# Post-norm block: tanh state-space recurrence, then a gated SiLU feed-forward

A Trainium2 kernel in raw Bass, and a series of changes to it. Each change is traced through the code, then its result is given.

The sequence is cut into 32 blocks of 16 steps by 8 batch rows. The tensor engine adds `A_T` times the previous tanh output into one of two `pre` banks, ScalarE applies tanh into a half of `h`, and the pair of `z_ready` and `h_ready` carries this chain step by step. Between chain steps the tensor engine prepares the next block's bank and runs the output projection, the transpose and the feed-forward matmuls of earlier blocks. The vector engine does both layer norms, the copies out of PSUM and the gating product, with `dve_step` ordering its dependent instructions. GpSimd copies the blocks of `x_sb` in turn into the two halves of `x_blk`, and the sync engine stores the two halves of `y`; counting semaphores guard the buffers that engines share and reuse.

## The reference

~~~python
import numpy as np
import jax
import jax.numpy as jnp
def _softmax(x, axis=-1):
    return jax.nn.softmax(x, axis=axis)
def _gelu(x):
    return jax.nn.gelu(x, approximate=True)
def _silu(x):
    return jax.nn.silu(x)
def _sigmoid(x):
    return jax.nn.sigmoid(x)
def _layernorm(x, axis=-1, eps=1e-05):
    m = jnp.mean(x, axis=axis, keepdims=True)
    v = jnp.var(x, axis=axis, keepdims=True)
    return (x - m) / jnp.sqrt(v + eps)
def _scatter_add(tgt, idx, src, axis=0):
    return tgt.at[idx].add(src)
def _segment_sum(src, seg, n):
    return jax.ops.segment_sum(src, seg, n)
kernel_name = 'mk_seq_postln_d1_jaxref_r8_d81b5e'
def setup_inputs(seed: int=0):
    np.random.seed(seed)
    _w = jnp.asarray
    def _L0_attn_setup():
        import jax, jax.numpy as jnp
        import numpy as np
        D_MODEL = 128
        D_STATE = 128
        BATCH = 8
        SEQ = 512
        key = jax.random.key(seed)
        ks = jax.random.split(key, 10)
        s = 0.1
        return {'x': jax.random.normal(ks[0], (BATCH, SEQ, D_MODEL), dtype=jnp.float32), 'Wi': jax.random.normal(ks[1], (D_STATE, D_MODEL), dtype=jnp.float32) * 0.02, 'bi': jnp.zeros((D_STATE,), dtype=jnp.float32), 'Ws': jax.random.normal(ks[2], (D_STATE, D_MODEL), dtype=jnp.float32) * 0.02, 'bs': jnp.zeros((D_STATE,), dtype=jnp.float32), 'Wo': jax.random.normal(ks[3], (D_MODEL, D_STATE), dtype=jnp.float32) * 0.02, 'bo': jnp.zeros((D_MODEL,), dtype=jnp.float32), 'A': jax.random.normal(ks[4], (D_STATE, D_STATE), dtype=jnp.float32) * s, 'B': jax.random.normal(ks[5], (D_STATE, D_STATE), dtype=jnp.float32) * s, 'C': jax.random.normal(ks[6], (D_STATE, D_STATE), dtype=jnp.float32) * s}
    _L0_attn_in = _L0_attn_setup()
    def _L0_ffn_setup():
        import jax, jax.numpy as jnp
        import numpy as np
        DIM = 128
        HIDDEN = 384
        SCALE = 1.0 / 127.0
        def _dequant(w_int, dtype):
            return w_int.astype(dtype) * jnp.asarray(SCALE, dtype)
        key = jax.random.key(seed)
        k_x, k_g, k_u, k_d = jax.random.split(key, 4)
        x = jax.random.normal(k_x, (4, 256, DIM), dtype=jnp.float32)
        w_gate = jax.random.randint(k_g, (HIDDEN, DIM), -127, 128, dtype=jnp.int32)
        w_up = jax.random.randint(k_u, (HIDDEN, DIM), -127, 128, dtype=jnp.int32)
        w_down = jax.random.randint(k_d, (DIM, HIDDEN), -127, 128, dtype=jnp.int32)
        return {'x': x, 'w_gate': w_gate, 'w_up': w_up, 'w_down': w_down}
    _L0_ffn_in = _L0_ffn_setup()
    _d = {'L0_attn_x': _L0_attn_in['x'], 'L0_attn_Wi': _L0_attn_in['Wi'], 'L0_attn_bi': _L0_attn_in['bi'], 'L0_attn_Ws': _L0_attn_in['Ws'], 'L0_attn_bs': _L0_attn_in['bs'], 'L0_attn_Wo': _L0_attn_in['Wo'], 'L0_attn_bo': _L0_attn_in['bo'], 'L0_attn_A': _L0_attn_in['A'], 'L0_attn_B': _L0_attn_in['B'], 'L0_attn_C': _L0_attn_in['C'], 'L0_ffn_w_gate': _L0_ffn_in['w_gate'], 'L0_ffn_w_up': _L0_ffn_in['w_up'], 'L0_ffn_w_down': _L0_ffn_in['w_down']}
    _x0 = _d['L0_attn_x']
    _d['L0_attn_x'] = jax.random.normal(jax.random.fold_in(jax.random.key(seed), 1), (8, 512, 128), dtype=_x0.dtype)
    del _x0
    return _d
def reference(L0_attn_x, L0_attn_Wi, L0_attn_bi, L0_attn_Ws, L0_attn_bs, L0_attn_Wo, L0_attn_bo, L0_attn_A, L0_attn_B, L0_attn_C, L0_ffn_w_gate, L0_ffn_w_up, L0_ffn_w_down):
    def _L0_attn_ref(x, Wi, bi, Ws, bs, Wo, bo, A, B, C):
        import jax, jax.numpy as jnp
        import numpy as np
        D_MODEL = 128
        D_STATE = 128
        BATCH = 8
        SEQ = 512
        u = jnp.einsum('bsd,nd->bsn', x, Wi) + bi
        sp = jnp.einsum('bsd,nd->bsn', x, Ws) + bs
        def step(state, inp):
            u_t, sp_t = inp
            state = jnp.tanh(state @ A.T + u_t @ B.T) + sp_t
            y_t = state @ C.T
            return (state, y_t)
        state0 = jnp.zeros((x.shape[0], A.shape[0]), dtype=x.dtype)
        _, ys = jax.lax.scan(step, state0, (u.transpose(1, 0, 2), sp.transpose(1, 0, 2)))
        ys = ys.transpose(1, 0, 2)
        out = jnp.einsum('bsn,dn->bsd', ys, Wo) + bo
        return out
    def _L0_ffn_ref(x, w_gate, w_up, w_down):
        import jax, jax.numpy as jnp
        import numpy as np
        DIM = 128
        HIDDEN = 384
        SCALE = 1.0 / 127.0
        def _dequant(w_int, dtype):
            return w_int.astype(dtype) * jnp.asarray(SCALE, dtype)
        wg = _dequant(w_gate, x.dtype)
        wu = _dequant(w_up, x.dtype)
        wd = _dequant(w_down, x.dtype)
        gate = jnp.einsum('bsd,hd->bsh', x, wg)
        up = jnp.einsum('bsd,hd->bsh', x, wu)
        h = jax.nn.silu(gate) * up
        return jnp.einsum('bsh,dh->bsd', h, wd)
    x = L0_attn_x
    x = _layernorm(x + _L0_attn_ref(x, L0_attn_Wi, L0_attn_bi, L0_attn_Ws, L0_attn_bs, L0_attn_Wo, L0_attn_bo, L0_attn_A, L0_attn_B, L0_attn_C), axis=-1)
    x = _layernorm(x + _L0_ffn_ref(x, L0_ffn_w_gate, L0_ffn_w_up, L0_ffn_w_down), axis=-1)
    return x
_drawn_inputs = setup_inputs
def setup_inputs(seed=0):
    import zlib
    import numpy as np
    out = dict(_drawn_inputs(seed))
    spreads = {'L0_attn_bi': (0.0, 0.1), 'L0_attn_bs': (0.0, 0.1), 'L0_attn_bo': (0.0, 0.1)}
    factors = {}
    for name, (base, spread) in spreads.items():
        noise = np.random.default_rng([zlib.crc32(name.encode()), seed]).standard_normal(out[name].shape)
        drawn = base * np.exp(spread * noise) if base else spread * noise
        out[name] = jnp.asarray(drawn.astype(out[name].dtype))
    for name, factor in factors.items():
        out[name] = (out[name] * factor).astype(out[name].dtype)
    return out
~~~

## The kernel

This version passes the check below.

~~~python
import concourse.bass as bass
from concourse import mybir
from contextlib import ExitStack
BATCH, SEQ, D, HIDDEN = 8, 512, 128, 384
STEPS = 16
BLK = STEPS * BATCH
NBLK = SEQ // STEPS
HT = HIDDEN // D
EPS = 1e-5
SCALE = 1.0 / 127.0
RSQRT_MAGIC = 0x5F3759DF - 0x40000000 - 0x00400000
NEWTON = 3
FILL = 512
X_CHUNKS = [(0, 256), (256, 1024), (1024, 4096)]
def post_ln_recurrent_block(nc, x_t, w_chain, w_out, bo_row, w_gate_up, w_down, out):
    fp32, int32 = mybir.dt.float32, mybir.dt.int32
    ALU = mybir.AluOpType
    TANH = mybir.ActivationFunctionType.Tanh
    ctx = ExitStack()
    with ctx:
        def sb(name, shape, dt=fp32):
            return ctx.enter_context(nc.sbuf_tensor(name, shape, dt))
        def bank(name):
            return ctx.enter_context(nc.psum_tensor(name, [128, 512], fp32))
        def sem(name):
            return ctx.enter_context(nc.semaphore(name))
        x_sb = sb("x_sb", [D, SEQ * BATCH])
        wc = sb("wc", [D, 4 * D + 2])
        A_T, B_T, Wi, Ws = (wc[:, i * D:(i + 1) * D] for i in range(4))
        bs_col, bi_col = wc[:, 4 * D:4 * D + 1], wc[:, 4 * D + 1:4 * D + 2]
        wo = sb("wo", [D, 2 * D])
        C, Wo_T = wo[:, 0:D], wo[:, D:2 * D]
        bo_sb = sb("bo_sb", [1, D])
        wgu_int = sb("wgu_int", [D, 2 * HIDDEN], int32)
        wd_int = sb("wd_int", [D, HT * D], int32)
        wgu = sb("wgu", [D, 2 * HIDDEN])
        wd = sb("wd", [D, HT * D])
        prev_x_T = sb("prev_x_T", [D, 2 * D])
        AWs_T, BWi_T = prev_x_T[:, 0:D], prev_x_T[:, D:2 * D]
        WoC_T = sb("WoC_T", [D, D])
        mix_x_T = sb("mix_x_T", [D, D])
        bias_rows = sb("bias_rows", [1, 3 * D])
        Abs_row, Bbi_row, z_bias = (bias_rows[0:1, i * D:(i + 1) * D] for i in range(3))
        out_bias = sb("out_bias", [BLK, D])
        bs_wide = sb("bs_wide", [D, BLK])
        ones = sb("ones", [128, BLK])
        warm = sb("warm", [128, 512], mybir.dt.bfloat16)
        ident = sb("ident", [128, 128])
        x_blk = sb("x_blk", [D, 2, BLK])
        h = sb("h", [D, 2, BLK])
        v1 = sb("v1", [BLK, D])
        x1 = sb("x1", [BLK, 2, D])
        x1_T = sb("x1_T", [D, BLK])
        th = sb("th", [D, HT, BLK])
        gt = sb("gt", [D, HT, BLK])
        hid = sb("hid", [D, HT, BLK])
        v2 = sb("v2", [BLK, D])
        y = sb("y", [BLK, 2, D])
        stats = sb("stats", [BLK, 2, 6])
        mv = sb("mv", [BLK, 2, 2])
        rs = sb("rs", [BLK, 2, 3])
        pre = [bank("pre_even"), bank("pre_odd")]
        mix_ps, x1T_ps, gate_ps, up_ps, down_ps = (
            bank(n) for n in ("mix_ps", "x1T_ps", "gate_ps", "up_ps", "down_ps"))
        setup_ps = bank("setup_ps")
        wc_loaded, wo_loaded, ffn_loaded = sem("wc_loaded"), sem("wo_loaded"), sem("ffn_loaded")
        x_loaded = [sem(f"x_loaded{i}") for i in range(len(X_CHUNKS))]
        consts_ready = sem("consts_ready")
        products = sem("products")
        folded = sem("folded")
        weights_ready = sem("weights_ready")
        x_blk_ready = sem("x_blk_ready")
        x_blk_used = sem("x_blk_used")
        z_ready = sem("z_ready")
        h_ready = sem("h_ready")
        mix_ready, mix_taken = sem("mix_ready"), sem("mix_taken")
        x1_ready = sem("x1_ready")
        x1T_ready, x1T_copied = sem("x1T_ready"), sem("x1T_copied")
        gate_ready, up_ready = sem("gate_ready"), sem("up_ready")
        th_ready = sem("th_ready")
        hid_ready = sem("hid_ready")
        down_ready, down_taken = sem("down_ready"), sem("down_taken")
        y_ready = sem("y_ready")
        y_stored = [sem("y_stored_even"), sem("y_stored_odd")]
        dve_step = sem("dve_step")
        LAST = NBLK - 1
        block = ctx.enter_context(nc.Block())
        @block.sync
        def _(sp):
            sp.dma_start(wc[:], w_chain[:, :]).then_inc(wc_loaded, 16)
            for i in (1, 2):
                a, b = X_CHUNKS[i]
                sp.dma_start(x_sb[:, a:b], x_t[:, a:b]).then_inc(x_loaded[i], 16)
            def store(k, parity):
                sp.wait_ge(y_ready, k + 1)
                sp.dma_start(out[bass.ds(k * BLK, BLK), :], y[:, parity, :]).then_inc(y_stored[parity], 16)
            with nc.sync.Fori(0, NBLK // 2) as j:
                store(j * 2, 0)
                store(j * 2 + 1, 1)
            for parity in range(2):
                sp.wait_ge(y_stored[parity], 16 * (NBLK // 2))
        @block.gpsimd
        def _(pool):
            nc.gpsimd.memset(warm[:], 0.0)
            nc.gpsimd.memset(ones[:], 1.0).then_inc(consts_ready, 1)
            pool.wait_ge(consts_ready, 1)
            nc.gpsimd.affine_select(out=ident[:], in_=ones[:], compare_op=ALU.is_equal, fill=0.0,
                                    base=0, pattern=[[-1, 128]],
                                    channel_multiplier=1).then_inc(consts_ready, 1)
            def copy_x(k, parity, first=False):
                if not first:
                    pool.wait_ge(x_blk_used, k - 1)
                nc.gpsimd.tensor_copy(x_blk[:, parity, :],
                                      x_sb[:, bass.ds(k * BLK, BLK)]).then_inc(x_blk_ready, 1)
            pool.wait_ge(x_loaded[0], 16)
            copy_x(0, 0, first=True)
            copy_x(1, 1, first=True)
            pool.wait_ge(x_loaded[1], 16)
            pool.wait_ge(x_loaded[2], 16)
            with nc.gpsimd.Fori(1, NBLK // 2) as j:
                copy_x(j * 2, 0)
                copy_x(j * 2 + 1, 1)
        @block.scalar
        def _(act):
            a, b = X_CHUNKS[0]
            act.dma_start(x_sb[:, a:b], x_t[:, a:b]).then_inc(x_loaded[0], 16)
            act.dma_start(wo[:], w_out[:, :]).then_inc(wo_loaded, 16)
            act.dma_start(bo_sb[:], bo_row[:, :]).then_inc(wo_loaded, 16)
            act.dma_start(wgu_int[:], w_gate_up[:, :]).then_inc(ffn_loaded, 16)
            act.dma_start(wd_int[:], w_down[:, :]).then_inc(ffn_loaded, 16)
            def chain_tanh(k, i, parity):
                act.wait_ge(z_ready, k * STEPS + i + 1)
                nc.scalar.activation(h[:, parity, i * BATCH:(i + 1) * BATCH],
                                     pre[parity][:, i * BATCH:(i + 1) * BATCH],
                                     TANH).then_inc(h_ready, 1)
            def gate_tanh(k, j):
                act.wait_ge(gate_ready, k + 1)
                nc.scalar.activation(th[:, j, :], gate_ps[:, j * BLK:(j + 1) * BLK], TANH,
                                     scale=0.5).then_inc(th_ready, 1)
            def period(k, parity, ffn=True):
                for i in range(STEPS):
                    chain_tanh(k, i, parity)
                    if ffn and 11 <= i < 11 + HT:
                        gate_tanh(k - 1, i - 11)
            period(0, 0, ffn=False)
            period(1, 1)
            with nc.scalar.Fori(1, NBLK // 2 - 1) as j:
                period(j * 2, 0)
                period(j * 2 + 1, 1)
            period(LAST - 1, 0)
            period(LAST, 1)
            for j in range(HT):
                gate_tanh(LAST, j)
        @block.tensor
        def _(pe):
            mm = nc.tensor.matmul
            def chain_step(k, i, parity):
                at = i * BATCH
                rhs = h[:, parity, at - BATCH:at] if i else h[:, 1 - parity, BLK - BATCH:BLK]
                pe.wait_ge(h_ready, k * STEPS + i)
                mm(pre[parity][:, at:at + BATCH], A_T, rhs, start=False, stop=True,
                   skip_group_check=True).then_inc(z_ready, 1)
            def pre_x(k, parity):
                mm(pre[parity][:, 0:BLK], BWi_T, x_sb[:, bass.ds(k * BLK, BLK)],
                   start=True, stop=False, skip_group_check=True)
            def pre_prev_x(k, parity):
                mm(pre[parity][:, 0:BLK], AWs_T, x_sb[:, bass.ds(k * BLK - BATCH, BLK)],
                   start=False, stop=False, skip_group_check=True)
            def pre_bias(parity):
                mm(pre[parity][:, 0:BLK], z_bias, ones[0:1, :], start=False, stop=True,
                   skip_group_check=True)
            def mix_x(k, parity, first=False):
                if not first:
                    pe.wait_ge(mix_taken, k)
                pe.wait_ge(x_blk_ready, k + 1)
                mm(mix_ps[:, 0:D], x_blk[:, parity, :], mix_x_T[:], start=True,
                   stop=False).then_inc(x_blk_used, 1)
            def mix_h(parity):
                mm(mix_ps[:, 0:D], h[:, parity, :], WoC_T[:], start=False,
                   stop=True).then_inc(mix_ready, 1)
            def transpose_x1(k, parity):
                pe.wait_ge(x1_ready, k + 1)
                nc.tensor.transpose(x1T_ps[:, 0:BLK], x1[:, parity, :],
                                    ident[:]).then_inc(x1T_ready, 1)
            def gate(k, j):
                pe.wait_ge(x1T_copied, k + 1)
                last = mm(gate_ps[:, j * BLK:(j + 1) * BLK], wgu[:, j * D:(j + 1) * D], x1_T[:],
                          start=True, stop=True)
                if j == HT - 1:
                    last.then_inc(gate_ready, 1)
            def up(j):
                last = mm(up_ps[:, j * BLK:(j + 1) * BLK], wgu[:, HIDDEN + j * D:HIDDEN + (j + 1) * D],
                          x1_T[:], start=True, stop=True)
                if j == HT - 1:
                    last.then_inc(up_ready, 1)
            def down(k, j, first):
                if j == 0:
                    pe.wait_ge(hid_ready, k + 1)
                    if not first:
                        pe.wait_ge(down_taken, k)
                last = mm(down_ps[:, 0:D], hid[:, j, :], wd[:, j * D:(j + 1) * D],
                          start=(j == 0), stop=(j == HT - 1))
                if j == HT - 1:
                    last.then_inc(down_ready, 1)
            def period(k, parity, chain=True, mix=True, ffn_down=2, nxt=True):
                for i in range(STEPS):
                    if not (isinstance(k, int) and k == 0 and i == 0):
                        chain_step(k, i, parity)
                    if i == 0 and mix:
                        mix_h(1 - parity)
                    if 1 <= i <= HT and ffn_down:
                        down(k - 2, i - 1, ffn_down == 1)
                    if nxt and i == 4:
                        pre_x(k + 1, 1 - parity)
                    if nxt and i == 5:
                        pre_prev_x(k + 1, 1 - parity)
                    if nxt and i == 6:
                        pre_bias(1 - parity)
                    if mix and i == 7:
                        transpose_x1(k - 1, 1 - parity)
                    if mix and 8 <= i < 8 + HT:
                        gate(k - 1, i - 8)
                    if mix and 11 <= i < 11 + HT:
                        up(i - 11)
                    if i == STEPS - 1 and not (isinstance(k, int) and k == 0):
                        mix_x(k, parity)
                    mm(setup_ps[:,0:FILL], warm[:,0:128], warm[:,0:FILL], start=True, stop=True)
            pe.wait_ge(wc_loaded, 16)
            mm(setup_ps[:, 0:D], Wi, B_T, start=True, stop=True)
            mm(setup_ps[:, D:2 * D], Ws, A_T, start=True, stop=True).then_inc(products, 1)
            mm(mix_ps[0:1, 0:D], bs_col, A_T, start=True, stop=True)
            mm(mix_ps[0:1, D:2 * D], bi_col, B_T, start=True, stop=True).then_inc(products, 1)
            pe.wait_ge(folded, 1)
            pe.wait_ge(x_loaded[0], 16)
            mm(pre[0][:, 0:BLK], BWi_T, x_sb[:, 0:BLK], start=True, stop=False, skip_group_check=True)
            mm(pre[0][:, BATCH:BLK], AWs_T, x_sb[:, 0:BLK - BATCH], start=False, stop=False,
               skip_group_check=True)
            pe.wait_ge(folded, 3)
            pe.wait_ge(consts_ready, 2)
            mm(pre[0][:, BATCH:BLK], Abs_row, ones[0:1, 0:BLK - BATCH], start=False, stop=False,
               skip_group_check=True)
            mm(pre[0][:, 0:BLK], Bbi_row, ones[0:1, :], start=False, stop=True,
               skip_group_check=True).then_inc(z_ready, 1)
            chain_step(0, 1, 0)
            pe.wait_ge(wo_loaded, 32)
            mm(gate_ps[:, 0:D], C, Wo_T, start=True, stop=True).then_inc(products, 1)
            chain_step(0, 2, 0)
            chain_step(0, 3, 0)
            pe.wait_ge(folded, 4)
            mm(up_ps[:, 0:D], Ws, WoC_T[:], start=True, stop=True).then_inc(products, 1)
            chain_step(0, 4, 0)
            pre_x(1, 1)
            chain_step(0, 5, 0)
            pre_prev_x(1, 1)
            chain_step(0, 6, 0)
            pre_bias(1)
            chain_step(0, 7, 0)
            pe.wait_ge(folded, 5)
            mm(down_ps[:, 0:D], bs_wide[:], WoC_T[:], start=True, stop=False)
            chain_step(0, 8, 0)
            mm(down_ps[:, 0:D], ones[0:1, :], bo_sb[:], start=False, stop=True).then_inc(products, 1)
            for i in range(9, STEPS):
                chain_step(0, i, 0)
            pe.wait_ge(folded, 7)
            mix_x(0, 0, first=True)
            pe.wait_ge(x_loaded[1], 16)
            pe.wait_ge(x_loaded[2], 16)
            pe.wait_ge(weights_ready, 2)
            period(1, 1, ffn_down=0)
            period(2, 0, ffn_down=1)
            period(3, 1)
            with nc.tensor.Fori(2, NBLK // 2 - 1) as j:
                period(j * 2, 0)
                period(j * 2 + 1, 1)
            period(LAST - 1, 0)
            period(LAST, 1, nxt=False)
            pe.wait_ge(h_ready, SEQ)
            mix_h(1)
            for j in range(HT):
                down(LAST - 1, j, False)
            transpose_x1(LAST, 1)
            for j in range(HT):
                gate(LAST, j)
            for j in range(HT):
                up(j)
            for j in range(HT):
                down(LAST, j, False)
        @block.vector
        def _(dve):
            class Counter:
                at = 0
            def steps(base):
                Counter.at = base
            def then(ins):
                Counter.at = Counter.at + 1
                ins.then_inc(dve_step, 1)
                dve.wait_ge(dve_step, Counter.at)
            def layernorm(dst, v, n, done):
                then(nc.vector.bn_stats(stats[:, n, :], v))
                nc.vector.nop(nofuse=True)
                then(nc.vector.bn_aggr(mv[:, n, :], stats[:, n, :]))
                mean, var = mv[:, n, 0:1], mv[:, n, 1:2]
                nh, r, t = rs[:, n, 0:1], rs[:, n, 1:2], rs[:, n, 2:3]
                then(nc.vector.tensor_scalar(nh, var, EPS, -0.5, ALU.add, ALU.mult))
                then(nc.vector.tensor_scalar(r.bitcast(int32), nh.bitcast(int32), -0.5,
                                             float(RSQRT_MAGIC), ALU.mult, ALU.add))
                for _ in range(NEWTON):
                    then(nc.vector.tensor_scalar(t, r, r, nh, ALU.mult, ALU.mult))
                    then(nc.vector.tensor_scalar(r, t, 1.5, r, ALU.add, ALU.mult))
                nc.vector.tensor_scalar(dst, v, mean, r, ALU.subtract, ALU.mult).then_inc(done, 1)
            LN_OPS = 4 + 2 * NEWTON
            def norm1(k, parity):
                dve.wait_ge(mix_ready, k + 1)
                nc.vector.tensor_tensor(v1[:], mix_ps[:, 0:D], out_bias[:], ALU.add).then_inc(mix_taken, 1)
                dve.wait_ge(mix_taken, k + 1)
                layernorm(x1[:, parity, :], v1[:], 0, x1_ready)
            def copy_x1T(k):
                dve.wait_ge(x1T_ready, k + 1)
                nc.vector.tensor_copy(x1_T[:], x1T_ps[:, 0:BLK]).then_inc(x1T_copied, 1)
            def hidden(k):
                dve.wait_ge(th_ready, HT * (k + 1))
                then(nc.vector.scalar_tensor_tensor(out=gt[:], in0=th[:], scalar=1.0,
                                                    in1=gate_ps[:, 0:HT * BLK].rearrange("p (j n) -> p j n", j=HT),
                                                    op0=ALU.add, op1=ALU.mult))
                dve.wait_ge(up_ready, k + 1)
                nc.vector.tensor_tensor(hid[:], gt[:], up_ps[:, 0:HT * BLK].rearrange("p (j n) -> p j n", j=HT),
                                        ALU.mult).then_inc(hid_ready, 1)
            def norm2(k, parity, stored=None):
                dve.wait_ge(down_ready, k + 1)
                nc.vector.tensor_tensor(v2[:], down_ps[:, 0:D], x1[:, parity, :], ALU.add).then_inc(down_taken, 1)
                dve.wait_ge(down_taken, k + 1)
                if stored is not None:
                    dve.wait_ge(y_stored[parity], stored * 16)
                layernorm(y[:, parity, :], v2[:], 1, y_ready)
            dve.wait_ge(products, 1)
            nc.vector.tensor_copy(prev_x_T[:, D:2 * D], setup_ps[:, 0:D])
            nc.vector.tensor_copy(prev_x_T[:, 0:D], setup_ps[:, D:2 * D]).then_inc(folded, 1)
            dve.wait_ge(products, 2)
            nc.vector.tensor_copy(bias_rows[0:1, 0:2 * D], mix_ps[0:1, 0:2 * D]).then_inc(folded, 1)
            dve.wait_ge(folded, 2)
            nc.vector.tensor_tensor(z_bias, Abs_row, Bbi_row, ALU.add).then_inc(folded, 1)
            dve.wait_ge(products, 3)
            nc.vector.tensor_copy(WoC_T[:], gate_ps[:, 0:D]).then_inc(folded, 1)
            dve.wait_ge(consts_ready, 2)
            nc.vector.tensor_scalar(bs_wide[:], ones[:], bs_col, None, ALU.mult).then_inc(folded, 1)
            dve.wait_ge(products, 4)
            nc.vector.tensor_tensor(mix_x_T[:], ident[:], up_ps[:, 0:D], ALU.add).then_inc(folded, 1)
            dve.wait_ge(products, 5)
            nc.vector.tensor_copy(out_bias[:], down_ps[:, 0:D]).then_inc(folded, 1)
            dve.wait_ge(folded, 7)
            dve.wait_ge(ffn_loaded, 32)
            nc.vector.tensor_scalar(wgu[:], wgu_int[:], SCALE, None, ALU.mult).then_inc(weights_ready, 1)
            nc.vector.tensor_scalar(wd[:], wd_int[:], SCALE, 0.5, ALU.mult, ALU.mult).then_inc(weights_ready, 1)
            steps(0)
            norm1(0, 0)
            copy_x1T(0)
            hidden(0)
            norm1(1, 1)
            copy_x1T(1)
            norm2(0, 0)
            hidden(1)
            norm1(2, 0)
            copy_x1T(2)
            norm2(1, 1)
            hidden(2)
            done = Counter.at
            per = 2 * LN_OPS + 1
            def period(k, parity, stored):
                norm1(k - 1, 1 - parity)
                copy_x1T(k - 1)
                norm2(k - 2, parity, stored)
                hidden(k - 1)
            with nc.vector.Fori(2, NBLK // 2) as j:
                steps((j - 2) * (2 * per) + done)
                period(j * 2, 0, j - 1)
                period(j * 2 + 1, 1, j - 1)
            steps(done + (NBLK - 4) * per)
            norm1(LAST, 1)
            norm2(LAST - 1, 0, NBLK // 2 - 1)
            copy_x1T(LAST)
            hidden(LAST)
            norm2(LAST, 1, NBLK // 2 - 1)
def kernel(L0_attn_x, L0_attn_Wi, L0_attn_bi, L0_attn_Ws, L0_attn_bs, L0_attn_Wo, L0_attn_bo,
           L0_attn_A, L0_attn_B, L0_attn_C, L0_ffn_w_gate, L0_ffn_w_up, L0_ffn_w_down):
    import numpy as np
    import concourse.bacc as bacc
    from concourse.bass_utils import run_bass_kernel_spmd
    cat = np.concatenate
    arrays = {
        "x_t": np.ascontiguousarray(np.transpose(L0_attn_x, (2, 1, 0))).reshape(D, SEQ * BATCH),
        "w_chain": cat([np.transpose(L0_attn_A), np.transpose(L0_attn_B), L0_attn_Wi, L0_attn_Ws,
                        np.reshape(L0_attn_bs, (D, 1)), np.reshape(L0_attn_bi, (D, 1))], axis=1),
        "w_out": cat([L0_attn_C, np.transpose(L0_attn_Wo)], axis=1),
        "bo_row": np.reshape(L0_attn_bo, (1, D)),
        "w_gate_up": cat([np.transpose(L0_ffn_w_gate), np.transpose(L0_ffn_w_up)], axis=1),
        "w_down": np.transpose(np.reshape(np.transpose(L0_ffn_w_down), (HT, D, D)), (1, 0, 2)).reshape(D, HT * D),
    }
    arrays = {n: np.ascontiguousarray(a) for n, a in arrays.items()}
    nc = bacc.Bacc("TRN2", target_bir_lowering=False, num_devices=1)
    ins = [nc.dram_tensor(n, a.shape, mybir.dt.from_np(a.dtype), kind="ExternalInput").ap()
           for n, a in arrays.items()]
    out = nc.dram_tensor("out", (SEQ * BATCH, D), mybir.dt.float32, kind="ExternalOutput").ap()
    post_ln_recurrent_block(nc, *ins, out)
    r = run_bass_kernel_spmd(nc, [arrays], core_ids=[0])
    rows = r.results[0]["out"]
    return np.ascontiguousarray(np.transpose(np.reshape(rows, (SEQ, BATCH, D)), (1, 0, 2)))
~~~

## The check

Each version is built for the chip and then run in the instruction-level simulator with its race detector on. The run must end, and the outputs must be finite and agree with the reference within bounds. A version can fail by a data race (a PSUM bank conflict among them), a semaphore race, a deadlock, NaN or inf, wrong values, a read of memory that it has not written, or a refusal by the build. The simulator fills memory that was never written with NaN and refuses most reads of bytes that still belong to an earlier tile.

## Change 1, to the kernel above

~~~diff
--- before.py
+++ after.py
@@ -101,7 +101,6 @@
                 sp.wait_ge(y_stored[parity], 16 * (NBLK // 2))
         @block.gpsimd
         def _(pool):
-            nc.gpsimd.memset(warm[:], 0.0)
             nc.gpsimd.memset(ones[:], 1.0).then_inc(consts_ready, 1)
             pool.wait_ge(consts_ready, 1)
             nc.gpsimd.affine_select(out=ident[:], in_=ones[:], compare_op=ALU.is_equal, fill=0.0,
~~~

The change removes GpSimd's `memset` of `warm` and keeps the filler matmul in the tensor engine's `period` that takes both operands from `warm`. Two things are to be checked: whether every element of `warm` that the filler matmul reads has been written before the read, and whether `consts_ready` still reaches the counts that its waiters expect.

`sb("warm", [128, 512], mybir.dt.bfloat16)` only reserves bytes. Besides that line, `warm` is named in two places: the deleted `memset`, and the filler `mm(setup_ps[:,0:FILL], warm[:,0:128], warm[:,0:FILL], start=True, stop=True)`. No DMA, copy or activation writes it. With `FILL` at 512 the filler reads all 512 columns on 128 partitions. The first filler comes in `period(1, 1, ffn_down=0)` at `i == 0`, after `chain_step` and `mix_h`. At that point no element of `warm` has been written, so the matmul reads uninitialised memory.

The deleted `memset` carried no `then_inc`. The `memset` of `ones` raises `consts_ready` to 1, GpSimd's own wait for 1 passes, and `affine_select` raises it to 2. The tensor and vector engines both wait for 2, so these counts hold.

On a chip the product would land in `setup_ps`, whose only readers finished before `folded` reached 1. The outputs would not change there; what is broken is the check's rule against reading unwritten memory.

Verdict: it reads memory that it has not written, or goes out of bounds.

Result: the version read memory that it had not written, or went out of bounds.

~~~text
RuntimeError: Attempt to read data for sbuf tensor warm (id: 21) accessed memory that's uninitialized
~~~

## Change 2, to the kernel above

~~~diff
--- before.py
+++ after.py
@@ -101,7 +101,6 @@
                 sp.wait_ge(y_stored[parity], 16 * (NBLK // 2))
         @block.gpsimd
         def _(pool):
-            nc.gpsimd.memset(warm[:], 0.0)
             nc.gpsimd.memset(ones[:], 1.0).then_inc(consts_ready, 1)
             pool.wait_ge(consts_ready, 1)
             nc.gpsimd.affine_select(out=ident[:], in_=ones[:], compare_op=ALU.is_equal, fill=0.0,
@@ -224,7 +223,7 @@
                         up(i - 11)
                     if i == STEPS - 1 and not (isinstance(k, int) and k == 0):
                         mix_x(k, parity)
-                    mm(setup_ps[:,0:FILL], warm[:,0:128], warm[:,0:FILL], start=True, stop=True)
+                    mm(setup_ps[:,0:FILL], A_T.bitcast(mybir.dt.bfloat16)[:,0:128], wc[:,0:256].bitcast(mybir.dt.bfloat16)[:,0:FILL], start=True, stop=True)
             pe.wait_ge(wc_loaded, 16)
             mm(setup_ps[:, 0:D], Wi, B_T, start=True, stop=True)
             mm(setup_ps[:, D:2 * D], Ws, A_T, start=True, stop=True).then_inc(products, 1)
~~~

The change removes the `memset` of `warm` and lets the filler matmul read the fp32 words of `wc` as bf16 through `bitcast`. Two things are to be checked: whether the bf16 values formed from halves of those words are harmless in a matmul into `setup_ps`, and whether the bitcast slices stay inside bytes of `wc` loaded before the first filler.

Each fp32 word of `wc` becomes two bf16 elements. The high half is the number cut short and stays finite. In the low half the bf16 exponent field is bits 7 to 14 of the word, which are low mantissa bits of the randomly drawn `L0_attn_A`. When all eight are ones the element is NaN or inf, which happens for about one low half in 256. `A_T.bitcast(mybir.dt.bfloat16)[:,0:128]` holds 128 x 128 elements, 8192 of them low halves, so about 32 are non-finite. The first filler, in `period(1, 1, ffn_down=0)`, takes these as its stationary operand.

`A_T` has 128 words, 256 bf16 elements, of which 128 are used. `wc[:,0:256]` gives 512 elements, exactly `FILL`. Both lie inside the 514 words that one DMA loads, and `pe.wait_ge(wc_loaded, 16)` precedes every matmul. The bytes are in range and loaded.

Nothing reads `setup_ps` after `folded` reaches 1, so a chip's outputs would survive; the check's demand for finite values is what fails.

Verdict: it produces NaN or inf.

Result: the version produced NaN or inf.

~~~text
NonfiniteError: wc has 35 nan elements, 0.213623046875%
~~~

## Change 3, to the kernel above

~~~diff
--- before.py
+++ after.py
@@ -10,7 +10,6 @@
 SCALE = 1.0 / 127.0
 RSQRT_MAGIC = 0x5F3759DF - 0x40000000 - 0x00400000
 NEWTON = 3
-FILL = 512
 X_CHUNKS = [(0, 256), (256, 1024), (1024, 4096)]
 def post_ln_recurrent_block(nc, x_t, w_chain, w_out, bo_row, w_gate_up, w_down, out):
     fp32, int32 = mybir.dt.float32, mybir.dt.int32
@@ -44,7 +43,6 @@
         out_bias = sb("out_bias", [BLK, D])
         bs_wide = sb("bs_wide", [D, BLK])
         ones = sb("ones", [128, BLK])
-        warm = sb("warm", [128, 512], mybir.dt.bfloat16)
         ident = sb("ident", [128, 128])
         x_blk = sb("x_blk", [D, 2, BLK])
         h = sb("h", [D, 2, BLK])
@@ -101,7 +99,6 @@
                 sp.wait_ge(y_stored[parity], 16 * (NBLK // 2))
         @block.gpsimd
         def _(pool):
-            nc.gpsimd.memset(warm[:], 0.0)
             nc.gpsimd.memset(ones[:], 1.0).then_inc(consts_ready, 1)
             pool.wait_ge(consts_ready, 1)
             nc.gpsimd.affine_select(out=ident[:], in_=ones[:], compare_op=ALU.is_equal, fill=0.0,
@@ -224,7 +221,6 @@
                         up(i - 11)
                     if i == STEPS - 1 and not (isinstance(k, int) and k == 0):
                         mix_x(k, parity)
-                    mm(setup_ps[:,0:FILL], warm[:,0:128], warm[:,0:FILL], start=True, stop=True)
             pe.wait_ge(wc_loaded, 16)
             mm(setup_ps[:, 0:D], Wi, B_T, start=True, stop=True)
             mm(setup_ps[:, D:2 * D], Ws, A_T, start=True, stop=True).then_inc(products, 1)
@@ -262,7 +258,7 @@
             for i in range(9, STEPS):
                 chain_step(0, i, 0)
             pe.wait_ge(folded, 7)
-            mix_x(0, 0, first=True)
+            mm(mix_ps[:, 0:D], x_sb[:, 0:BLK], mix_x_T[:], start=True, stop=False)
             pe.wait_ge(x_loaded[1], 16)
             pe.wait_ge(x_loaded[2], 16)
             pe.wait_ge(weights_ready, 2)
@@ -297,7 +293,6 @@
                 dve.wait_ge(dve_step, Counter.at)
             def layernorm(dst, v, n, done):
                 then(nc.vector.bn_stats(stats[:, n, :], v))
-                nc.vector.nop(nofuse=True)
                 then(nc.vector.bn_aggr(mv[:, n, :], stats[:, n, :]))
                 mean, var = mv[:, n, 0:1], mv[:, n, 1:2]
                 nh, r, t = rs[:, n, 0:1], rs[:, n, 1:2], rs[:, n, 2:3]
@@ -309,6 +304,7 @@
                     then(nc.vector.tensor_scalar(r, t, 1.5, r, ALU.add, ALU.mult))
                 nc.vector.tensor_scalar(dst, v, mean, r, ALU.subtract, ALU.mult).then_inc(done, 1)
             LN_OPS = 4 + 2 * NEWTON
+            PERIOD_OPS = 2 * (1 + LN_OPS) + 1
             def norm1(k, parity):
                 dve.wait_ge(mix_ready, k + 1)
                 nc.vector.tensor_tensor(v1[:], mix_ps[:, 0:D], out_bias[:], ALU.add).then_inc(mix_taken, 1)
~~~

The change removes `warm` and its filler matmuls, feeds block 0's mix matmul from `x_sb`, drops the `nop` in `layernorm` and adds the constant `PERIOD_OPS`. Two things are to be checked: whether the `x_blk_used` counts that `copy_x` awaits still come without deadlock and protect `x_blk`, and whether `dve_step` alone orders `bn_aggr` after `bn_stats`.

`copy_x(k)` waits for `x_blk_used` at `k - 1`. Block 0's matmul no longer increments it, so `mix_x(k)` now leaves the count at k, and `copy_x(k)` waits for `mix_x(k - 1)`. The earlier reader of the same half, `mix_x(k - 2)`, finishes before that one because matmuls complete in program order. `copy_x(1)` needs no count, so `mix_x(1)` finds `x_blk_ready` at 2 and raises `x_blk_used` to 1. That frees `copy_x(2)`, and so on up to `copy_x(31)`, which needs 30 and gets it from `mix_x(30)`. The half is protected and no circle forms. Block 0 reads columns 0 to 127 of `x_sb`, after `x_loaded[0]` and `folded` at 7.

`then` attaches an increment of `dve_step` to `bn_stats` and waits for `Counter.at` before `bn_aggr` is issued. The `nop` carried no increment. Each layer norm still makes 10 increments and each period 2 * 10 + 1 = 21, which equals `per`. `PERIOD_OPS` is never read, so the order and the bases hold. The filler carried no increment and no wait, and nothing read its product, so no count that orders another buffer changes.

Verdict: it passes the check.

Result: the version passed the check.

## Change 4, to the kernel above

~~~diff
--- before.py
+++ after.py
@@ -10,7 +10,6 @@
 SCALE = 1.0 / 127.0
 RSQRT_MAGIC = 0x5F3759DF - 0x40000000 - 0x00400000
 NEWTON = 3
-FILL = 512
 X_CHUNKS = [(0, 256), (256, 1024), (1024, 4096)]
 def post_ln_recurrent_block(nc, x_t, w_chain, w_out, bo_row, w_gate_up, w_down, out):
     fp32, int32 = mybir.dt.float32, mybir.dt.int32
@@ -44,7 +43,6 @@
         out_bias = sb("out_bias", [BLK, D])
         bs_wide = sb("bs_wide", [D, BLK])
         ones = sb("ones", [128, BLK])
-        warm = sb("warm", [128, 512], mybir.dt.bfloat16)
         ident = sb("ident", [128, 128])
         x_blk = sb("x_blk", [D, 2, BLK])
         h = sb("h", [D, 2, BLK])
@@ -101,7 +99,6 @@
                 sp.wait_ge(y_stored[parity], 16 * (NBLK // 2))
         @block.gpsimd
         def _(pool):
-            nc.gpsimd.memset(warm[:], 0.0)
             nc.gpsimd.memset(ones[:], 1.0).then_inc(consts_ready, 1)
             pool.wait_ge(consts_ready, 1)
             nc.gpsimd.affine_select(out=ident[:], in_=ones[:], compare_op=ALU.is_equal, fill=0.0,
@@ -224,7 +221,6 @@
                         up(i - 11)
                     if i == STEPS - 1 and not (isinstance(k, int) and k == 0):
                         mix_x(k, parity)
-                    mm(setup_ps[:,0:FILL], warm[:,0:128], warm[:,0:FILL], start=True, stop=True)
             pe.wait_ge(wc_loaded, 16)
             mm(setup_ps[:, 0:D], Wi, B_T, start=True, stop=True)
             mm(setup_ps[:, D:2 * D], Ws, A_T, start=True, stop=True).then_inc(products, 1)
~~~

The change removes `FILL`, the `warm` buffer, its `memset` and the filler matmul at the end of each step of the tensor engine's `period`. Two things are to be checked: whether semaphores alone order every shared buffer once the filler's time is gone, and whether no remaining instruction needs `warm` or what the filler left in `setup_ps`.

`pre_x(k + 1, 1 - parity)` overwrites the bank that block `k - 1` used; `chain_step(k, 0)` has already waited for `h_ready` at 16k, which that block's last tanh supplies. `mix_x(k)` waits for `mix_taken` at k. `down(k - 2)` waits for `hid_ready` at `k - 1` and `down_taken` at `k - 2`, and it precedes `gate(k - 1)` and `up`, so `gate_ps` and `up_ps` have been read. In period 1 the wait for `folded` at 7 does this. `gate(k - 2)` waited for `x1T_copied`, which frees `x1T_ps` for the next transpose.

In SBUF, `h`, `x1_T` and `hid` are rewritten only after `z_ready`, `x1T_ready` and `up_ready`. Each comes from a matmul later than the old readers, and the Trainium skill (TensorE: Matmul & The Clock Gate) states that matmuls complete in program order. `x_blk_used` and `y_stored` guard `x_blk` and `y`. `x1` is rewritten only after `norm2` has read it and `x1T_ready` has come, and `th` only after the `gate` that follows the wait for `hid_ready`. None of this counts time.

Only the deleted lines used `warm` and `FILL`. `setup_ps` is read by two vector copies before `folded` reaches 1 and by nothing later.

Verdict: it passes the check.

Result: the version passed the check.

## Change 5, on top of change 4

~~~diff
--- before.py
+++ after.py
@@ -78,8 +78,7 @@
         th_ready = sem("th_ready")
         hid_ready = sem("hid_ready")
         down_ready, down_taken = sem("down_ready"), sem("down_taken")
-        y_ready = sem("y_ready")
-        y_stored = [sem("y_stored_even"), sem("y_stored_odd")]
+        y_ready, y_stored = sem("y_ready"), sem("y_stored")
         dve_step = sem("dve_step")
         LAST = NBLK - 1
         block = ctx.enter_context(nc.Block())
@@ -91,12 +90,11 @@
                 sp.dma_start(x_sb[:, a:b], x_t[:, a:b]).then_inc(x_loaded[i], 16)
             def store(k, parity):
                 sp.wait_ge(y_ready, k + 1)
-                sp.dma_start(out[bass.ds(k * BLK, BLK), :], y[:, parity, :]).then_inc(y_stored[parity], 16)
+                sp.dma_start(out[bass.ds(k * BLK, BLK), :], y[:, parity, :]).then_inc(y_stored, 16)
             with nc.sync.Fori(0, NBLK // 2) as j:
                 store(j * 2, 0)
                 store(j * 2 + 1, 1)
-            for parity in range(2):
-                sp.wait_ge(y_stored[parity], 16 * (NBLK // 2))
+            sp.wait_ge(y_stored, 16 * NBLK)
         @block.gpsimd
         def _(pool):
             nc.gpsimd.memset(ones[:], 1.0).then_inc(consts_ready, 1)
@@ -293,7 +291,6 @@
                 dve.wait_ge(dve_step, Counter.at)
             def layernorm(dst, v, n, done):
                 then(nc.vector.bn_stats(stats[:, n, :], v))
-                nc.vector.nop(nofuse=True)
                 then(nc.vector.bn_aggr(mv[:, n, :], stats[:, n, :]))
                 mean, var = mv[:, n, 0:1], mv[:, n, 1:2]
                 nh, r, t = rs[:, n, 0:1], rs[:, n, 1:2], rs[:, n, 2:3]
@@ -305,6 +302,7 @@
                     then(nc.vector.tensor_scalar(r, t, 1.5, r, ALU.add, ALU.mult))
                 nc.vector.tensor_scalar(dst, v, mean, r, ALU.subtract, ALU.mult).then_inc(done, 1)
             LN_OPS = 4 + 2 * NEWTON
+            PERIOD_OPS = 2 * (1 + LN_OPS) + 1
             def norm1(k, parity):
                 dve.wait_ge(mix_ready, k + 1)
                 nc.vector.tensor_tensor(v1[:], mix_ps[:, 0:D], out_bias[:], ALU.add).then_inc(mix_taken, 1)
@@ -321,12 +319,12 @@
                 dve.wait_ge(up_ready, k + 1)
                 nc.vector.tensor_tensor(hid[:], gt[:], up_ps[:, 0:HT * BLK].rearrange("p (j n) -> p j n", j=HT),
                                         ALU.mult).then_inc(hid_ready, 1)
-            def norm2(k, parity, stored=None):
+            def norm2(k, parity, reuse=True):
                 dve.wait_ge(down_ready, k + 1)
                 nc.vector.tensor_tensor(v2[:], down_ps[:, 0:D], x1[:, parity, :], ALU.add).then_inc(down_taken, 1)
                 dve.wait_ge(down_taken, k + 1)
-                if stored is not None:
-                    dve.wait_ge(y_stored[parity], stored * 16)
+                if reuse:
+                    dve.wait_ge(y_stored, 16 * (k - 1))
                 layernorm(y[:, parity, :], v2[:], 1, y_ready)
             dve.wait_ge(products, 1)
             nc.vector.tensor_copy(prev_x_T[:, D:2 * D], setup_ps[:, 0:D])
@@ -353,29 +351,29 @@
             hidden(0)
             norm1(1, 1)
             copy_x1T(1)
-            norm2(0, 0)
+            norm2(0, 0, reuse=False)
             hidden(1)
             norm1(2, 0)
             copy_x1T(2)
-            norm2(1, 1)
+            norm2(1, 1, reuse=False)
             hidden(2)
             done = Counter.at
             per = 2 * LN_OPS + 1
-            def period(k, parity, stored):
+            def period(k, parity):
                 norm1(k - 1, 1 - parity)
                 copy_x1T(k - 1)
-                norm2(k - 2, parity, stored)
+                norm2(k - 2, parity)
                 hidden(k - 1)
             with nc.vector.Fori(2, NBLK // 2) as j:
                 steps((j - 2) * (2 * per) + done)
-                period(j * 2, 0, j - 1)
-                period(j * 2 + 1, 1, j - 1)
+                period(j * 2, 0)
+                period(j * 2 + 1, 1)
             steps(done + (NBLK - 4) * per)
             norm1(LAST, 1)
-            norm2(LAST - 1, 0, NBLK // 2 - 1)
+            norm2(LAST - 1, 0)
             copy_x1T(LAST)
             hidden(LAST)
-            norm2(LAST, 1, NBLK // 2 - 1)
+            norm2(LAST, 1)
 def kernel(L0_attn_x, L0_attn_Wi, L0_attn_bi, L0_attn_Ws, L0_attn_bs, L0_attn_Wo, L0_attn_bo,
            L0_attn_A, L0_attn_B, L0_attn_C, L0_ffn_w_gate, L0_ffn_w_up, L0_ffn_w_down):
     import numpy as np
~~~

The change merges the two `y_stored` semaphores into one, makes `norm2` wait for `16 * (k - 1)` on it, drops the `nop` in `layernorm` and adds `PERIOD_OPS`. Two things are to be checked: whether that count implies that the store of block `k - 2` has finished with its half of `y`, and whether `dve_step` alone orders `bn_aggr` after `bn_stats`.

`store` waits only for `y_ready` at `k + 1`, and both parities now add 16 to one `y_stored`. The prologue's `norm2(0, 0, reuse=False)` and `norm2(1, 1, reuse=False)` raise `y_ready` to 2, so the stores of blocks 0 and 1 can be in flight together. The first reuse is `norm2(2, 0)` in `period(4, 0)`: it waits for 16 * (2 - 1) = 16 and then overwrites `y[:, 0, :]`.

A 128-partition store runs on 16 DMA engines, each adding 1 when its own part lands. The Trainium skill (DMA: Bandwidth & Descriptors) states that a later DMA's early increments can fill an earlier one's count. Fourteen engines done with store 0, one done with both stores and one with neither give 14 + 2 + 0 = 16, while store 0 still reads its half. So 16 does not identify store 0, and this wait is a semaphore race.

`then` gives `bn_stats` an increment of `dve_step` and waits for it before `bn_aggr`. The `nop` carried none, so this order holds; `PERIOD_OPS` is unused.

Verdict: it fails with a semaphore race.

Result: the version failed with a semaphore race.

~~~text
SemaphoreRace: DVE (I-1232) waits for semaphore $126 y_stored >= 16, which can be met by SP (I-71) (incremented it to 16) and also by SP (I-81) (incremented it to 32): on hardware the wait may pass after either.
~~~

## Change 6, on top of change 4

~~~diff
--- before.py
+++ after.py
@@ -305,6 +305,7 @@
                     then(nc.vector.tensor_scalar(r, t, 1.5, r, ALU.add, ALU.mult))
                 nc.vector.tensor_scalar(dst, v, mean, r, ALU.subtract, ALU.mult).then_inc(done, 1)
             LN_OPS = 4 + 2 * NEWTON
+            PERIOD_OPS = 2 * (1 + LN_OPS) + 1
             def norm1(k, parity):
                 dve.wait_ge(mix_ready, k + 1)
                 nc.vector.tensor_tensor(v1[:], mix_ps[:, 0:D], out_bias[:], ALU.add).then_inc(mix_taken, 1)
@@ -361,21 +362,21 @@
             hidden(2)
             done = Counter.at
             per = 2 * LN_OPS + 1
-            def period(k, parity, stored):
+            def period(k, parity):
                 norm1(k - 1, 1 - parity)
                 copy_x1T(k - 1)
-                norm2(k - 2, parity, stored)
+                norm2(k - 2, parity)
                 hidden(k - 1)
             with nc.vector.Fori(2, NBLK // 2) as j:
                 steps((j - 2) * (2 * per) + done)
-                period(j * 2, 0, j - 1)
-                period(j * 2 + 1, 1, j - 1)
+                period(j * 2, 0)
+                period(j * 2 + 1, 1)
             steps(done + (NBLK - 4) * per)
             norm1(LAST, 1)
-            norm2(LAST - 1, 0, NBLK // 2 - 1)
+            norm2(LAST - 1, 0)
             copy_x1T(LAST)
             hidden(LAST)
-            norm2(LAST, 1, NBLK // 2 - 1)
+            norm2(LAST, 1)
 def kernel(L0_attn_x, L0_attn_Wi, L0_attn_bi, L0_attn_Ws, L0_attn_bs, L0_attn_Wo, L0_attn_bo,
            L0_attn_A, L0_attn_B, L0_attn_C, L0_ffn_w_gate, L0_ffn_w_up, L0_ffn_w_down):
     import numpy as np
~~~

The change drops the `stored` argument from the vector engine's `period` and from its later `norm2` calls, which then use the default `None`, and adds the constant `PERIOD_OPS`. Two things are to be checked: whether `norm2` overwrites a half of `y` only after the store of block `k - 2` has read it, and whether the `steps` bases still match the `dve_step` increments.

`norm2` still has `stored=None` and guards its wait with `if stored is not None:`. Every call now omits the argument, so the vector engine never waits on either `y_stored` semaphore. `norm2(0, 0)` raises `y_ready` to 1, and the sync engine then issues the store that reads `y[:, 0, :]`. In the first trip of the vector loop, j = 2, `period(4, 0)` calls `norm2(2, 0)`, whose last `tensor_scalar` writes that same half.

Its waits are on `down_ready`, `down_taken` and `dve_step`, raised by the tensor and vector engines. The store raises only `y_stored[0]`, which nobody but the sync engine's closing lines awaits. No chain of waits leads from the end of that DMA's read to the write, so the two race, and block 2's values can go out in block 0's rows.

The bases are intact: two layer norms of 10 increments and one in `hidden` make 21, equal to `per`, and the prologue gives 53. The dropped waits incremented nothing, and `PERIOD_OPS` is unused.

Verdict: it fails with a data race.

Result: the version failed with a data race.

~~~text
RaceCondition: Single-core race (core 0)
WRITE(y) without proper synchronization with prior op READ(y) that updates y_stored_even to 16, but this WRITE only waited on y_stored_even >= 0. The prior op is SDMA packets on HWDGE queue of SP (qSPDynamicHW) engines 0,1,2,3,4,5,6,7,8,9,10,11,12,13,14,15 (#3 on engine 0).
Prior Instruction I-71 :  SP DMACopy out=[dt.float32@out_set:R[SP_tmp_69][[128, 128], [1, 128]], R64[SP_bcreg1_lo:SP_bcreg1_hi]] in=[dt.float32@y_set:[[256, 128], [1, 128]], R64[SP_bcreg1_lo:SP_bcreg1_hi]] queue=qSPDynamicHW mode=Copy oob_is_err=True cce_op=AluOpType.bypass single_packet=False ant_dge_precooked=True  update:S[y_stored_even]+=16
[cut]
~~~

## Change 7, to the kernel above

~~~diff
--- before.py
+++ after.py
@@ -101,7 +101,6 @@
                 sp.wait_ge(y_stored[parity], 16 * (NBLK // 2))
         @block.gpsimd
         def _(pool):
-            nc.gpsimd.memset(warm[:], 0.0)
             nc.gpsimd.memset(ones[:], 1.0).then_inc(consts_ready, 1)
             pool.wait_ge(consts_ready, 1)
             nc.gpsimd.affine_select(out=ident[:], in_=ones[:], compare_op=ALU.is_equal, fill=0.0,
@@ -224,7 +223,6 @@
                         up(i - 11)
                     if i == STEPS - 1 and not (isinstance(k, int) and k == 0):
                         mix_x(k, parity)
-                    mm(setup_ps[:,0:FILL], warm[:,0:128], warm[:,0:FILL], start=True, stop=True)
             pe.wait_ge(wc_loaded, 16)
             mm(setup_ps[:, 0:D], Wi, B_T, start=True, stop=True)
             mm(setup_ps[:, D:2 * D], Ws, A_T, start=True, stop=True).then_inc(products, 1)
~~~

The change removes the `memset` of `warm` and the filler matmul that read it, leaving `warm` and `FILL` declared. Two things are to be checked: whether semaphores alone order the tensor engine's accesses to shared buffers once the filler no longer separates the steps, and whether no remaining instruction reads `warm` or depends on the filler's write to `setup_ps`.

The tensor engine waits in front of each reused bank. `chain_step(k, 0)` needs `h_ready` at 16k, so block `k - 1` has been read before `pre_x(k + 1, 1 - parity)` rewrites its bank. `mix_x(k)` needs `mix_taken` at k, and `down` needs `down_taken` together with `hid_ready`. The latter also shows that the vector engine has finished with `gate_ps` and `up_ps` before the next `gate`; in period 1 `folded` at 7 does so. `gate` needs `x1T_copied`, which frees `x1T_ps` for the following transpose.

For the buffers that other engines rewrite, the counts come from matmuls issued after the old readers, and matmuls complete in program order: `z_ready` for `h`, `x1T_ready` for `x1_T`, `up_ready` for `hid`. For `x_blk` and `x1` the reader itself raises the count, `x_blk_used` or `x1T_ready`. The filler carried no `then_inc` and no wait, so every count is unchanged.

`warm` stays allocated, but after the two deletions no instruction reads or writes it. The vector copies of `setup_ps` finish before `folded` reaches 1, ahead of every `period`, and nothing later reads that bank.

Verdict: it passes the check.

Result: the version passed the check.
